# A change to a kernel

A Trainium2 kernel in raw Bass for eight cores. Each change is traced through the code before it is run; then its result is given, and at the end why.

## The inputs

From the reference program:

~~~python
kernel_name = 'mk_sandwich_d1_jaxref_1024_f1374e'
def setup_inputs(seed: int = 0):
    np.random.seed(seed)
    _w = jnp.asarray
    def _L0_attn_setup():
        import math
        import jax, jax.numpy as jnp
        import numpy as np
        D_MODEL = 1024
        N_HEADS = 16
        D_K = D_MODEL // N_HEADS
        EPS = 1e-06
        def _kernel_feats(data, P):
            norm = 1.0 / math.sqrt(math.sqrt(D_K))
            proj = jnp.einsum('bhnd,fd->bhnf', data * norm, P)
            return jax.nn.relu(proj) + 1e-06
        key = jax.random.key(seed)
        ks = jax.random.split(key, 10)
        B, N = (4, 8192)
        s = 1.0 / math.sqrt(D_MODEL)
        inp = {'x': jax.random.normal(ks[0], (B, N, D_MODEL), jnp.float32), 'Wq': jax.random.normal(ks[1], (D_MODEL, D_MODEL), jnp.float32) * s, 'bq': jnp.zeros((D_MODEL,), jnp.float32), 'Wk': jax.random.normal(ks[2], (D_MODEL, D_MODEL), jnp.float32) * s, 'bk': jnp.zeros((D_MODEL,), jnp.float32), 'Wv': jax.random.normal(ks[3], (D_MODEL, D_MODEL), jnp.float32) * s, 'bv': jnp.zeros((D_MODEL,), jnp.float32), 'Wo': jax.random.normal(ks[4], (D_MODEL, D_MODEL), jnp.float32) * s, 'bo': jnp.zeros((D_MODEL,), jnp.float32), 'P': jax.random.normal(ks[5], (D_K, D_K), jnp.float32)}
        return inp
    _L0_attn_in = _L0_attn_setup()
    def _L0_ffn_setup():
        import jax, jax.numpy as jnp
        import numpy as np
        MANT_BITS = 8
        _PWL_X = jnp.linspace(-4.0, 4.0, 33, dtype=jnp.float32)
        _PWL_Y = 0.5 * _PWL_X * (1.0 + jax.lax.erf(_PWL_X / jnp.sqrt(jnp.float32(2.0))))
        def float2fix(x, mantissa_bits):
            s = jnp.float32(2.0 ** mantissa_bits)
            q = jnp.round(x * s) / s
            return x + jax.lax.stop_gradient(q - x)
        def pwlin_gelu_basic(x, mantissa_bits_in, mantissa_bits_out):
            xq = float2fix(x, mantissa_bits_in)
            y = jnp.interp(xq, _PWL_X, _PWL_Y)
            y = jnp.where(xq > 4.0, xq, jnp.where(xq < -4.0, jnp.float32(0.0), y))
            return float2fix(y, mantissa_bits_out)
        key = jax.random.key(seed)
        k_x, k_w1, k_b1, k_w2, k_b2 = jax.random.split(key, 5)
        dim, ff_dim = (1024, 4096)
        B, S = (32, 512)
        sc1 = 1.0 / np.sqrt(dim)
        sc2 = 1.0 / np.sqrt(ff_dim)
        return {'x': jax.random.normal(k_x, (B, S, dim), dtype=jnp.float32), 'w1': jax.random.uniform(k_w1, (dim, ff_dim), jnp.float32, -sc1, sc1), 'b1': jax.random.uniform(k_b1, (ff_dim,), jnp.float32, -sc1, sc1), 'w2': jax.random.uniform(k_w2, (ff_dim, dim), jnp.float32, -sc2, sc2), 'b2': jax.random.uniform(k_b2, (dim,), jnp.float32, -sc2, sc2)}
    _L0_ffn_in = _L0_ffn_setup()
    _d = {
        "L0_attn_x": _L0_attn_in["x"],
        "L0_attn_Wq": _L0_attn_in["Wq"],
        "L0_attn_bq": _L0_attn_in["bq"],
        "L0_attn_Wk": _L0_attn_in["Wk"],
        "L0_attn_bk": _L0_attn_in["bk"],
        "L0_attn_Wv": _L0_attn_in["Wv"],
        "L0_attn_bv": _L0_attn_in["bv"],
        "L0_attn_Wo": _L0_attn_in["Wo"],
        "L0_attn_bo": _L0_attn_in["bo"],
        "L0_attn_P": _L0_attn_in["P"],
        "L0_ffn_w1": _L0_ffn_in["w1"],
        "L0_ffn_b1": _L0_ffn_in["b1"],
        "L0_ffn_w2": _L0_ffn_in["w2"],
        "L0_ffn_b2": _L0_ffn_in["b2"],
    }
    _x0 = _d["L0_attn_x"]
    _d["L0_attn_x"] = jax.random.normal(jax.random.fold_in(jax.random.key(seed), 1), (32, 2048, 1024), dtype=_x0.dtype)
    del _x0
    return _d
~~~

## The kernel

This version passes the check below. Parts that the changes do not touch are left out, as marked.

~~~python
import contextlib
import numpy as np
import ml_dtypes
import concourse.bass as bass
import concourse.mybir as mybir
from concourse.bass_utils import run_bass_kernel_spmd
F32 = mybir.dt.float32
BF16 = mybir.dt.bfloat16
I32 = mybir.dt.int32
AF = mybir.ActivationFunctionType
ALU = mybir.AluOpType
BFNP = ml_dtypes.bfloat16
B, N, D, H, DK, FF = 32, 2048, 1024, 16, 64, 4096
NCORES = 8
BCORE = B // NCORES
NT = BCORE * N // 128
NBLK = NT // 2
NQ = 8
LAG = 3
CNORM = float(DK ** -0.25)
EPS_LN = 1e-5
EPS_ATT = 1e-6
MAGIC = 49152.0
class Prog:
    ENGS = ("T", "V", "S", "G", "Y")
    def __init__(self, nc, es):
        self.nc, self.es = nc, es
        self.sem, self.count = {}, {}
        self.ops = {e: [] for e in self.ENGS}
        self.seen = {e: {} for e in self.ENGS}
        for e in ("T", "V", "S", "G"):
            self.semaphore(e)
    def semaphore(self, name):
        if name not in self.sem:
            self.sem[name] = self.es.enter_context(self.nc.semaphore("s_" + name))
            self.count[name] = 0
        return self.sem[name]
    def emit(self, eng, fn, waits, sig, step, own):
        sem = self.semaphore(sig) if sig else None
# ... lines 40 to 53 left out
        def run(h):
            for s, v in (todo[:-1] if own else todo):
                h.wait_ge(s, v)
            ins = fn(h)
            if own and todo:
                ins.wait_op(todo[-1][0], todo[-1][1], "sem-ge")
            if sem is not None:
                ins.then_inc(sem, step)
        self.ops[eng].append(run)
        return tok
    def V(self, fn, *waits, own=True):
        return self.emit("V", fn, waits, "V", 1, own)
    def S(self, fn, *waits, own=True):
        return self.emit("S", fn, waits, "S", 1, own)
    def G(self, fn, *waits):
        return self.emit("G", fn, waits, "G", 1, True)
    def T(self, fn, *waits, sig=False):
        return self.emit("T", fn, waits, "T" if sig else None, 1, False)
    def dma(self, eng, sig, out, in_, *waits):
        return self.emit(eng, lambda h: h.dma_start(out=out, in_=in_), waits, sig, 16, False)
    def done(self, eng, sig):
        n = self.count[sig]
        s = self.sem[sig]
        self.ops[eng].append(lambda h: h.wait_ge(s, n))
def build_program():
    nc = bass.Bass("TRN2", target_bir_lowering=False)
    def inp(name, shape, dt=F32):
        return nc.dram_tensor(name, shape, dt, kind="ExternalInput").ap()
# ... lines 82 to 99 left out
    yout = nc.dram_tensor("yout", [BCORE, N, D], F32, kind="ExternalOutput").ap()
    qscr = nc.dram_tensor("qscr", [NBLK, 128, 8, 256], BF16).ap()
    mscr = nc.dram_tensor("mscr", [BCORE, 128, 8 * D], BF16).ap()
    w2scr = nc.dram_tensor("w2scr", [128, 32 * D], BF16).ap()
    xtile = [xin[t // 16, (t % 16) * 128:(t % 16) * 128 + 128, :] for t in range(NT)]
    ytile = [yout[t // 16, (t % 16) * 128:(t % 16) * 128 + 128, :] for t in range(NT)]
    es = contextlib.ExitStack()
    with es:
        p = Prog(nc, es)
        base = 16512
        KB = 1024
        def sb(name, kb, cols, dt):
            off = base + int(kb * KB)
            return nc.alloc_sbuf_tensor_at(name, [128, cols], dt, offset=off, align_bytes=32)[:]
# ... lines 114 to 124 left out
        xr = [sb(f"xr{i}", k, D, F32) for i, k in enumerate((128, 132, 136, 140, 156, 160))]
# ... lines 126 to 149 left out
        rr = [sb(f"rr{i}", 112 + 4 * i, D, F32) for i in range(2)]
# ... lines 151 to 165 left out
        junk = sb("junk", 202.5, D, BF16)
# ... lines 167 to 172 left out
        st = sb("st", 206.75, 96, F32)
# ... lines 174 to 176 left out
        c_half, c_q, c_seg, c_mag = (cst[:, k:k + 1] for k in range(4))
        bk = [es.enter_context(nc.psum_tensor(f"bk{i}", [128, 512], F32)) for i in range(8)]
        bk = [b[:] for b in bk]
        psT = bk[4].bitcast(BF16)
        def chunks(ap, n=4):
            return ap.rearrange("p (c j) -> p c j", c=n)
# ... lines 183 to 185 left out
        def load_w(name, k, dst, src, *w):
            return p.dma("Y", f"{name}{k}", seg3(dst, 8)[:, 2 * k:2 * k + 2, :],
                         rows(src)[:, 2 * k:2 * k + 2, :], *w)
        def cast_w(k, dst, src, t_src):
            a, b = (slice((2 * k + i) * D, (2 * k + i + 1) * D) for i in range(2))
            return [p.V(lambda v: v.tensor_copy(out=dst[:, a], in_=src[:, a]), t_src),
                    p.S(lambda s: s.copy(out=dst[:, b], in_=src[:, b]), t_src)]
        for out, src in ((pbf, pbd_d), (idb, idb_d), (bqn, bq_d), (bkn, bk_d)):
            t_c0 = p.dma("Y", "c0", out, src)
        t_x[0] = p.dma("Y", "x0", xr[0], xtile[0])
        t_wk = [load_w("lk", k, wkf, wk_n) for k in range(4)]
        t_x[1] = p.dma("Y", "x1", xr[1], xtile[1])
        t_wv = [load_w("lv", k, wvf, wv_t) for k in range(4)]
        for t in range(2, 4):
            t_x[t] = p.dma("Y", f"x{t}", xr[t], xtile[t])
        t_one = p.V(lambda v: v.memset(one, 1.0))
        t_z = p.V(lambda v: v.memset(sel, 0.0))
        for col, val in ((c_half, -0.5), (c_q, 0.25), (c_seg, -31.5 / 64.0), (c_mag, MAGIC)):
# ... lines 204 to 212 left out
        def ln_stats(t):
            c = 12 * (t % 2)
            s6 = st[:, c:c + 12]
            a = p.V(lambda v: v.bn_stats(out=s6[:, 0:6], in_=xr[t % 4][:, 0:512]), t_x[t], t_mv.get(t - 2))
            b = p.V(lambda v: v.bn_stats(out=s6[:, 6:12], in_=xr[t % 4][:, 512:1024]))
            return b, s6
        def ln_aggr(t, b, s6):
            t_mv[t] = p.V(lambda v: v.bn_aggr(out=mv[:, 2 * t:2 * t + 2], in_=s6), b)
            ve = st[:, 24 + t % 4:25 + t % 4]
            g = p.G(lambda g: g.tensor_scalar(out=ve, in0=mv[:, 2 * t + 1:2 * t + 2], scalar1=1.0,
                                              scalar2=EPS_LN, op0=ALU.mult, op1=ALU.add),
                    t_mv[t], t_rs.get(t - 4))
            t_rs[t] = p.G(lambda g: g.tensor_tensor(out=rsA[:, t:t + 1], in0=ve, in1=c_half,
                                                    op=ALU.pow), g, t_cst)
        t_tp, t_te = {}, {}
        def ln_apply(t):
            t_xn[t] = p.V(lambda v: v.tensor_scalar(
                out=xn[t % 2], in0=xr[t % 4], scalar1=mv[:, 2 * t:2 * t + 1],
                scalar2=rsA[:, t:t + 1], op0=ALU.subtract, op1=ALU.mult),
                t_mv[t], t_rs[t], t_tp.get(t - 2))
        def load_x(t):
            t_x[t] = p.dma("Y", f"x{t % 4}", xr[t % 4], xtile[t], t_xn[t - 4])
        t_qmm = {}
        def ln_transpose(t, free):
            for c in range(8):
                tt = p.T(lambda e, c=c: e.transpose(psT[:, c * 128:c * 128 + 128],
                                                    in_=xn[t % 2][:, c * 128:c * 128 + 128],
                                                    identity=idb),
                         *((t_xn[t], free) if c == 0 else ()), sig=(c == 7))
            t_tp[t] = tt
        def ln_evac(t):
            q = (t % 4) * 128
            t_te[t] = p.V(lambda v: v.tensor_copy(out=xnT[(t // 4) % 2][:, :, q:q + 128],
                                                  in_=chunks(psT, 8)),
                          t_tp[t], t_qmm.get(t // 4 - 2))
        def ln_transpose_dma(t):
            q = (t % 4) * 128
            t_te[t] = p.emit("Y", lambda h: h.dma_start_transpose(
                out=xnT[(t // 4) % 2][:, :, q:q + 128], in_=xn[t % 2]),
                (t_xn[t], t_qmm.get(t // 4 - 2)), f"t{t % 2}", 16, False)
            t_tp[t] = t_te[t]
        t_fe = {}
        def fold(name, hf, src, dst, banks, t_src, ev):
            for d in range(8):
                n = hf * 8 + d
                i = banks[n % len(banks)]
                for c in range(4):
                    o = (hf * 4 + c) * D + d * 128
                    tt = p.T(lambda e, o=o, c=c, i=i: e.matmul(
                        bk[i][:, c * 128:c * 128 + 128], lhsT=src[:, o:o + 128], rhs=pbb,
                        start=(c == 0), stop=(c == 3)),
                        *((*t_src[4 * hf:4 * hf + 4], t_pbb, *t_free.get(i, ())) if c == 0 else ()),
                        sig=(c == 3))
                out = dst[:, d * D + hf * 512:d * D + hf * 512 + 512]
                if ev[n % len(ev)] == "S":
                    t_free[i] = [p.S(lambda s, out=out, i=i: s.copy(out=out, in_=bk[i]), tt)]
                else:
                    t_free[i] = [p.V(lambda v, out=out, i=i: v.tensor_copy(out=out, in_=bk[i]), tt)]
                t_fe[name] = [*t_fe.get(name, ())[-1:], *t_free[i]]
# ... lines 272 to 275 left out
        for c in range(8):
            t_bk = p.T(lambda e, c=c: e.matmul(bk[5 + c // 4][:, (c % 4) * 128:(c % 4) * 128 + 128],
                                               lhsT=bkx[:, c * 128:c * 128 + 128], rhs=pbf,
                                               start=True, stop=True),
                       *((t_bkx,) if c == 0 else ()), sig=(c == 7))
        t_bqe = p.V(lambda v: v.tensor_copy(out=bqn, in_=bk[7][:, 0:8]), t_bq)
        for hf in range(2):
            t_bkb = p.V(lambda v, hf=hf: v.tensor_scalar(
                out=bkb[:, hf * 512:hf * 512 + 512], in0=bk[5 + hf], scalar1=EPS_ATT, scalar2=None,
                op0=ALU.add), t_bk)
        ln_aggr(0, *ln_stats(0))
        ln_apply(0)
# ... lines 288 to 299 left out
        for out, src in ((b1s, b1_d), (mskb, mskb_d), (msk16, msk16_d.rearrange("p (c j) -> p c j", j=16))):
            t_c1 = p.dma("Y", "c1", out, src)
        t_sel = p.dma("Y", "c2", sel[0:48], sel_d, t_z)
        t_wq = [load_w("lq", k, wqf, wq_n, *t_wkc[2 * k:2 * k + 2]) for k in range(4)]
        def centre_bo(t_in):
            m = st[:, 90:91]
            r = p.V(lambda v: v.reduce_sum(out=m, in_=bot, axis=mybir.AxisListType.X), t_in)
            r = p.V(lambda v: v.tensor_scalar(out=m, in0=m, scalar1=-1.0 / D, scalar2=None,
                                              op0=ALU.mult), r)
            return p.V(lambda v: v.tensor_scalar(out=bot, in0=bot, scalar1=m, scalar2=None,
                                                 op0=ALU.add), r)
        t_ka, t_kf, t_ve, t_qe, t_kv, t_kve, t_qs = {}, {}, {}, {}, {}, {}, {}
        def k_proj(t):
            for hf in range(2):
                for d in range(8):
                    tt = p.T(lambda e, d=d, hf=hf: e.matmul(
                        bk[hf], lhsT=xnT[(t // 4) % 2][:, d, (t % 4) * 128:(t % 4) * 128 + 128],
                        rhs=wkp[:, d * D + hf * 512:d * D + hf * 512 + 512],
                        start=(d == 0), stop=(d == 7)),
                        *((t_te[t], *t_fe["k"], *t_free[hf]) if d == 0 else ()), sig=(d == 7))
                t_ka[(t, hf)] = p.V(lambda v, hf=hf: v.tensor_tensor(
                    out=kf[t % 2][:, hf * 512:hf * 512 + 512], in0=bk[hf],
                    in1=bkb[:, hf * 512:hf * 512 + 512], op=ALU.add),
                    tt, t_bkb, t_kv.get(t - 2))
                t_free[hf] = [t_ka[(t, hf)]]
        def k_floor(t):
            t_kf[t] = p.V(lambda v: v.tensor_scalar(out=kf[t % 2], in0=kf[t % 2], scalar1=EPS_ATT,
                                                    scalar2=None, op0=ALU.max), t_ka[(t, 1)])
        def v_proj(t):
            for hf in range(2):
                for d in range(8):
                    tt = p.T(lambda e, d=d, hf=hf: e.matmul(
                        bk[2 + hf], lhsT=xnT[(t // 4) % 2][:, d, (t % 4) * 128:(t % 4) * 128 + 128],
                        rhs=wv[:, d * D + hf * 512:d * D + hf * 512 + 512],
                        start=(d == 0), stop=(d == 7)),
                        *((t_te[t], *t_wvc, *t_free[2 + hf]) if d == 0 else ()), sig=(d == 7))
                t_ve[t] = p.S(lambda s, hf=hf: s.copy(out=vt[t % 2][:, hf * 4:hf * 4 + 4, 0:128],
                                                      in_=chunks(bk[2 + hf])), tt, t_kv.get(t - 2))
                t_free[2 + hf] = [t_ve[t]]
        def q_proj(b, c):
            n = b * 8 + c
            bi = c % 2
            for d in range(8):
                tt = p.T(lambda e, d=d: e.matmul(
                    bk[bi], lhsT=wqp[:, d * D + c * 128:d * D + c * 128 + 128],
                    rhs=xnT[b % 2][:, d, :], start=(d == 0), stop=(d == 7)),
                    *((t_te[4 * b + 3], *t_free[bi], *t_fe["q"]) if d == 0 else ()), sig=(d == 7))
            t_qmm[b] = tt
            t_qe[n] = p.S(lambda s: s.activation(out=qst[n % 4], in_=bk[bi], func=AF.Relu,
                                                 bias=bqn[:, c:c + 1]), tt, t_bqe, t_qs.get(n - 4))
            t_free[bi] = [t_qe[n]]
        def q_store(n):
            b, c = divmod(n, 8)
            t_qs[n] = p.dma("Y", f"q{n % 4}", qscr[2 * b:2 * b + 2, :, c, :].rearrange("b p j -> p b j"),
                            qst[n % 4].rearrange("p (b j) -> p b j", b=2), t_qe[n])
        def kv_acc(t):
            s, u = divmod(t, 16)
            for c in range(8):
                b = bk[5 + c // 3]
                o = (c % 3) * 129
                tt = p.T(lambda e, c=c, b=b, o=o: e.matmul(
                    b[:, o:o + 129], lhsT=kf[t % 2][:, c * 128:c * 128 + 128],
                    rhs=vt[t % 2][:, c, 0:129], start=(u == 0 and c % 3 == 0),
                    stop=(u == 15 and c in (2, 5, 7))),
                    *((t_kf[t], t_ve[t], t_cst, t_bkb, *t_kve.get(s - 1, ())) if c == 0 else ()),
                    sig=(c == 7))
            t_kv[t] = tt
        t_mk, t_ks, t_kt, t_ch, t_ms = {}, {}, {}, {}, {}
        def kv_out(s):
            t_kve[s] = []
            for i, n in enumerate((3, 3, 2)):
                t_kve[s].append(p.S(lambda e, i=i, n=n: e.copy(
                    out=kvs[:, 3 * i:3 * i + n, :],
                    in_=bk[5 + i][:, 0:129 * n].rearrange("p (c j) -> p c j", j=129)),
                    t_kv[16 * s + 15], t_mk.get(s - 1), t_bkb))
        def kv_mask(s):
            for c in range(8):
                tt = p.V(lambda v, c=c: v.scalar_tensor_tensor(
                    out=kvb[:, c, :], in0=bvb[:, c * 128:c * 128 + 128], scalar=kvs[:, c, 128:129],
                    in1=kvs[:, c, 0:128], op0=ALU.mult, op1=ALU.add),
                    *t_kve[s], t_kt.get(s - 1), t_c1, t_bvb)
            t_ks[s] = p.V(lambda v: v.tensor_tensor(
                out=ksz[s], in0=msk16, in1=kvs[:, :, 128:129].to_broadcast([128, 8, 16]),
                op=ALU.mult))
            t_mk[s] = p.V(lambda v: v.tensor_tensor(
                out=kvb, in0=kvb, in1=mskb.unsqueeze(1).to_broadcast([128, 8, 128]), op=ALU.mult), tt)
        def kv_transpose(s, free):
            for c in range(8):
                tt = p.T(lambda e, c=c: e.transpose(psT[:, c * 128:c * 128 + 128], in_=kvb[:, c, :],
                                                    identity=idb),
                         *((t_mk[s], free) if c == 0 else ()), sig=(c == 7))
            t_kt[s] = tt
            return p.V(lambda v: v.tensor_copy(out=kvT, in_=psT), tt, t_ms.get((s - 1, 7, "mm")))
        def k_const(s, free):
            for c in range(8):
                tt = p.T(lambda e, c=c: e.matmul(bk[4][0:16, 0:1], lhsT=ksz[s][:, c, :],
                                                 rhs=one[:, 0:1], start=(c == 0), stop=(c == 7)),
                         *((t_ks[s], free) if c == 0 else ()), sig=(c == 7))
            t_ch[s] = p.V(lambda v: v.tensor_scalar(
                out=chs[0:16, s:s + 1], in0=bk[4][0:16, 0:1], scalar1=EPS_ATT, scalar2=EPS_ATT,
                op0=ALU.mult, op1=ALU.add), tt)
            return t_ch[s]
        t_kte = {}
        t_mb = {}
        def m_chunk(s, c, banks, i):
            out = mst[i]
            te = []
            for hf in range(2):
                b = bk[banks[hf]]
                tt = p.T(lambda e, hf=hf, b=b: e.matmul(
                    b, lhsT=kvT[:, c * 128:c * 128 + 128],
                    rhs=wo[:, c * D + hf * 512:c * D + hf * 512 + 512], start=True, stop=True),
                    t_kte[s], *t_wo, *t_free[banks[hf]], sig=True)
                half = out[:, hf * 512:hf * 512 + 512]
                if hf:
                    te.append(p.V(lambda v, b=b, half=half: v.tensor_copy(out=half, in_=b), tt, t_mb.get(i)))
                else:
                    te.append(p.S(lambda e, b=b, half=half: e.copy(out=half, in_=b), tt, t_mb.get(i)))
                t_free[banks[hf]] = te[-1:]
            t_ms[(s, c, "mm")] = tt
            t_mb[i] = t_ms[(s, c, "st")] = p.dma("Y", f"m{i}", mscr[s, :, c * D:c * D + D], out, *te)
        t_wo = []
        def centre_wo(c):
            a = stwo[:, c * D:c * D + D]
            m = st[:, 80 + c:81 + c]
            r = p.V(lambda v: v.reduce_sum(out=m, in_=a, axis=mybir.AxisListType.X), t_wof[c // 2], t_fq)
            r = p.V(lambda v: v.tensor_scalar(out=m, in0=m, scalar1=-1.0 / D, scalar2=None,
                                              op0=ALU.mult), r)
            t_wo[:] = [p.V(lambda v: v.tensor_scalar(out=wo[:, c * D:c * D + D], in0=a, scalar1=m,
                                                     scalar2=None, op0=ALU.add), r)]
        FB = [bk[2], bk[3]]
        HB = [bk[6], bk[7]]
        ACC = [bk[0], bk[1], bk[4], bk[5]]
# ... lines 433 to 435 left out
        t_w1mm, t_k, t_y0, t_y1, t_seg, t_j, t_d, t_p, t_z, t_y = ({} for _ in range(10))
        t_w2mm, t_w2l, t_acc, t_dr, t_fr, t_fi, t_add, t_st, t_sd = ({} for _ in range(9))
        t_jk = {0: None}
        def load_q(J):
            w = t_o[(J - 2, 1)] if J >= 2 else (t_ka[(NT - 1, 1)], t_kv.get(NT - 1))[J]
            n = 8 * (J // 2)
            t_qf[J] = p.dma("Y", f"f{J % 2}", qf[J % 2], qscr[J], w, *(t_qs[n + c] for c in range(4, 8)))
        def load_x2(m, *t_w):
            w = t_add[m - 6] if m >= 6 else (t_xn[NT - 1] if m < 4 else t_qmm[15])
            t_x2l[m] = p.dma("Y", f"x{m % 6}", xr[m % 6], xtile[m], w, *t_w)
        def load_m(s, k):
            w = t_o[(8 * s - 1, 1)] if s else t_ka[(NT - 1, 1)]
            a = slice(2 * k * D, 2 * k * D + 2 * D)
            t_m.setdefault(s, []).append(p.dma("Y", f"msb{k}", msb[:, a], mscr[s][:, a], w,
                                               t_ms[(s, 2 * k, "st")], t_ms[(s, 2 * k + 1, "st")]))
        def load_w2(n, *w):
            o = (n % 16) * 2 * D
            t_w2l[n] = p.dma("Y", f"w{n % 6}", w2r[n % 6], w2scr[:, o:o + 2 * D], t_w2,
                             t_w2mm.get((n - 6) // 2), *w)
        def fr_den(J):
            s = J // 8
            for c in range(8):
                tt = p.T(lambda e, c=c: e.matmul(FB[0][0:16, 0:256], lhsT=ksz[s][:, c, :],
                                                 rhs=qf[J % 2][:, c, :], start=(c == 0), stop=(c == 7)),
                         *((t_qf[J], t_ks[s], *f_free[0]) if c == 0 else ()), sig=(c == 7))
            a = p.V(lambda v: v.tensor_scalar(out=rden[0:16], in0=FB[0][0:16, 0:256],
                                              scalar1=chs[0:16, s:s + 1], scalar2=None, op0=ALU.add),
                    tt, t_ch[s], t_hl.get(J - 1), t_zero)
            f_free[0] = [a]
            b = p.V(lambda v: v.reciprocal(out=rden[0:16], in_=rden[0:16]), a)
            h = p.V(lambda v: v.tensor_copy(out=hilo[0:16], in_=rden[0:16]), b, t_bc.get(J - 1))
            t_hl[J] = p.V(lambda v: v.tensor_tensor(out=hilo[32:48], in0=rden[0:16], in1=hilo[0:16],
                                                    op=ALU.subtract), h)
        def fr_bc(J, k):
            f = (k + 1) % 2
            for i in range(2):
                c = 2 * k + i
                tt = p.T(lambda e, c=c, i=i: e.matmul(
                    FB[f][:, i * 256:i * 256 + 256], lhsT=sel[:, c * 128:c * 128 + 128],
                    rhs=hilo, start=(i == 0), stop=(i == 1)),
                    *((t_hl[J], t_sel, *f_free[f]) if i == 0 else ()), sig=(i == 1))
            t_bc[J] = tt
            t_bc[(J, k)] = tt
        def fr_qn(J, k):
            f = (k + 1) % 2
            a = qf[J % 2][:, 2 * k:2 * k + 2, :]
            t_qn[J] = p.V(lambda v: v.scalar_tensor_tensor(
                out=a, in0=a, scalar=EPS_ATT, in1=chunks(FB[f], 2), op0=ALU.add, op1=ALU.mult),
                t_bc[(J, k)])
            f_free[f] = [t_qn[J]]
        def o_seed(J, s2):
            for hf in range(2):
                f_free[hf] = [p.S(lambda s, hf=hf: s.copy(out=FB[hf], in_=bot[:, hf * 512:hf * 512 + 512]),
                                  t_bo, *f_free[hf], own=False)]
        def acc_seed(j, n):
            hf = n % 2
            t_sd[(j, n)] = p.S(lambda s: s.copy(out=ACC[n], in_=b2t[:, hf * 512:hf * 512 + 512]),
                               t_b2, t_dr.get((j - 1, n)), *t_acc0, own=False)
        def fr_o(J, s2):
            for hf in range(2):
                b = FB[hf]
                for c in range(8):
                    tt = p.T(lambda e, c=c, b=b, hf=hf: e.matmul(
                        b, lhsT=qf[J % 2][:, c, s2 * 128:s2 * 128 + 128],
                        rhs=msb[:, c * D + hf * 512:c * D + hf * 512 + 512],
                        start=False, stop=(c == 7), skip_group_check=True),
                        *((t_qn[J], *t_m[J // 8], *f_free[hf]) if c == 0 else ()), sig=(c == 7))
                t_o[(J, s2, hf)] = tt
            t_o[(J, s2)] = tt
        def fr_sq(J, s2):
            o = 46 + 5 * s2
            col = lambda i: st[:, o + i:o + i + 1]
            for hf in range(2):
                a = p.S(lambda s, hf=hf: s.activation(out=junk[:, hf * 512:hf * 512 + 512], in_=FB[hf],
                                                      func=AF.Square, accum_out=col(hf)),
                        t_o[(J, s2, hf)], t_or.get((J - 1, s2)), t_jk[0], own=False)
            t_jk[0] = t_osq[(J, s2)] = a
            g = p.G(lambda g: g.tensor_tensor(out=col(2), in0=col(0), in1=col(1), op=ALU.add), a)
            g = p.G(lambda g: g.tensor_scalar(out=col(3), in0=col(2), scalar1=1.0 / D, scalar2=EPS_LN,
                                              op0=ALU.mult, op1=ALU.add), g)
            t_or[(J, s2)] = p.G(lambda g: g.tensor_tensor(out=col(4), in0=col(3), in1=c_half,
                                                          op=ALU.pow), g, t_x2.get((J - 1, s2)))
        def fr_x2(J, s2):
            m = 2 * J + s2
            r = st[:, 50 + 5 * s2:51 + 5 * s2]
            for hf in range(2):
                a = xr[m % 6][:, hf * 512:hf * 512 + 512]
                t = p.V(lambda v, a=a, hf=hf: v.scalar_tensor_tensor(
                    out=a, in0=FB[hf], scalar=r, in1=a, op0=ALU.mult, op1=ALU.add),
                    t_or[(J, s2)], t_x2l[m])
                f_free[hf] = [t]
            t_x2[(J, s2)] = t
        def fr_sq2(J, s2):
            m = 2 * J + s2
            o = 56 + 5 * s2
            col = lambda i: st[:, o + i:o + i + 1]
            mean = mv[:, 2 * m:2 * m + 1]
            a = p.S(lambda s: s.activation(out=junk, in_=xr[m % 6], func=AF.Square, accum_out=col(0)),
                    t_x2[(J, s2)], t_x2r.get((J - 1, s2)), t_jk[0], own=False)
            t_jk[0] = a
            b = p.G(lambda g: g.tensor_tensor(out=col(1), in0=mean, in1=mean, op=ALU.mult),
                    t_mv[m], t_x2r.get((J - 1, s2)))
            g = p.G(lambda g: g.tensor_scalar(out=col(2), in0=col(0), scalar1=1.0 / D, scalar2=EPS_LN,
                                              op0=ALU.mult, op1=ALU.add), a)
            g = p.G(lambda g: g.tensor_tensor(out=col(3), in0=col(2), in1=col(1), op=ALU.subtract), g)
            t_x2r[(J, s2)] = p.G(lambda g: g.tensor_tensor(out=col(4), in0=col(3), in1=c_half,
                                                           op=ALU.pow), g, t_xa.get((J - 1, s2)))
        def fr_xn(J, s2):
            m = 2 * J + s2
            mean, r = mv[:, 2 * m:2 * m + 1], st[:, 60 + 5 * s2:61 + 5 * s2]
            t_xa[(J, s2)] = p.V(lambda v: v.tensor_scalar(
                out=xn2, in0=xr[m % 6], scalar1=mean, scalar2=r, op0=ALU.subtract, op1=ALU.mult),
                t_x2r[(J, s2)], t_xt.get((J, 0) if s2 else (J - 1, 1)), t_tp[NT - 1])
        def fr_t(J, s2):
            b = FB[s2].bitcast(BF16)
            for c in range(8):
                tt = p.T(lambda e, c=c: e.transpose(b[:, c * 128:c * 128 + 128],
                                                    in_=xn2[:, c * 128:c * 128 + 128], identity=idb),
                         *((t_xa[(J, s2)], *f_free[s2]) if c == 0 else ()), sig=(c == 7))
            t_xt[(J, s2)] = tt
        def fr_te(J, s2):
            b = FB[s2].bitcast(BF16)
            t_xe[(J, s2)] = p.V(lambda v: v.tensor_copy(
                out=xnF[J % 2][:, :, s2 * 128:s2 * 128 + 128], in_=chunks(b, 8)),
                t_xt[(J, s2)], t_w1mm.get((8 * (J - 2) + 7, 1)), t_kv[NT - 1], t_mk[BCORE - 1])
            f_free[s2] = [t_xe[(J, s2)]]
        def fr_t_dma(J, s2):
            t_xt[(J, s2)] = t_xe[(J, s2)] = p.emit("Y", lambda h: h.dma_start_transpose(
                out=xnF[J % 2][:, :, s2 * 128:s2 * 128 + 128], in_=xn2),
                (t_xa[(J, s2)], t_w1mm.get((8 * (J - 2) + 7, 1)), t_kv[NT - 1], t_mk[BCORE - 1]),
                f"t{s2}", 16, False)
        def ff_w1(g, a):
            j, i = divmod(g, NQ)
            for sub in range(2):
                fc = 4 * i + 2 * a + sub
                for d in range(8):
                    tt = p.T(lambda e, d=d, fc=fc, sub=sub: e.matmul(
                        HB[a][:, sub * 256:sub * 256 + 256],
                        lhsT=w1[:, d * FF + fc * 128:d * FF + fc * 128 + 128], rhs=xnF[j % 2][:, d, :],
                        start=(sub == 0 and d == 0), stop=(sub == 1 and d == 7)),
                        *((t_xe[(j, 0)], t_xe[(j, 1)], t_w1, t_k.get((g - 1, a)), t_kve[BCORE - 1][2])
                          if sub == 0 and d == 0 else ()), sig=(sub == 1 and d == 7))
            t_w1mm[(g, a)] = tt
        def ff_k(g, a):
            i = g % NQ
            for sub in range(2):
                fc = 4 * i + 2 * a + sub
                o = a * 512 + sub * 256
                t_k[(g, a)] = p.S(lambda s, sub=sub, fc=fc, o=o: s.activation(
                    out=kbuf[g % 2][:, o:o + 256], in_=HB[a][:, sub * 256:sub * 256 + 256],
                    func=AF.Identity, scale=256.0, bias=b1s[:, fc:fc + 1]),
                    t_w1mm[(g, a)], t_j.get(g - 2), t_seg.get(g - 2), t_b1s, t_lastm)
        def ff_seg(g):
            t_seg[g] = p.S(lambda s: s.activation(out=segb, in_=kbuf[g % 2], func=AF.Identity,
                                                  scale=1.0 / 64.0, bias=c_seg),
                           t_k[(g, 1)], t_y1.get(g - 1), *t_lastq)
        def ff_y01(g):
            t_y0[g] = p.S(lambda s: s.activation(out=y0b[g % 2], in_=segb, func=AF.Gelu, scale=0.25),
                          t_seg[g], t_z.get(g - 2), t_qmm[15])
            t_y1[g] = p.S(lambda s: s.activation(out=y1b, in_=segb, func=AF.Gelu, scale=0.25,
                                                 bias=c_q), t_p.get(g - 1))
        def ff_j(g):
            t_j[g] = p.V(lambda v: v.tensor_scalar(out=jbi, in0=kbuf[g % 2], scalar1=63,
                                                   scalar2=None, op0=ALU.bitwise_and),
                         t_k[(g, 1)], t_y.get(g - 1), t_qmm[15])
        def ff_d(g):
            t_d[g] = p.V(lambda v: v.tensor_tensor(out=y1b, in0=y1b, in1=y0b[g % 2],
                                                   op=ALU.subtract), t_y1[g])
        def ff_p(g):
            t_p[g] = p.V(lambda v: v.tensor_tensor(out=jbf, in0=jbi, in1=y1b,
                                                   op=ALU.mult), t_d[g], t_j[g])
        def ff_z(g):
            t_z[g] = p.V(lambda v: v.scalar_tensor_tensor(out=jbf, in0=jbf,
                                                          scalar=1.0 / 64.0, in1=y0b[g % 2],
                                                          op0=ALU.mult, op1=ALU.add), t_p[g])
        def ff_y(g):
            t_y[g] = p.V(lambda v: v.tensor_scalar(out=yb[g % 3], in0=jbf, scalar1=MAGIC,
                                                   scalar2=MAGIC, op0=ALU.add, op1=ALU.subtract),
                         t_z[g], t_w2mm.get(g - 3), t_kt[BCORE - 1])
        def ff_w2(q):
            j, i = divmod(q, NQ)
            for n in range(4):
                s2, hf = divmod(n, 2)
                for f in range(4):
                    pr = 2 * q + f // 2
                    tt = p.T(lambda e, f=f, pr=pr, n=n, s2=s2, hf=hf: e.matmul(
                        ACC[n], lhsT=yb[q % 3][:, f * 256 + s2 * 128:f * 256 + s2 * 128 + 128],
                        rhs=w2r[pr % 6][:, (f % 2) * D + hf * 512:(f % 2) * D + hf * 512 + 512],
                        start=False, stop=(i == 7 and f == 3), skip_group_check=True),
                        t_y[q], t_w2l[pr], t_sd[(j, n)], sig=(f == 3 and (n == 3 or i == 7)))
                t_acc[(q, n)] = tt
            t_w2mm[q] = tt
        def fi_drain(j, n):
            s2, hf = divmod(n, 2)
            o = 28 + 9 * s2
            t_dr[(j, n)] = p.V(lambda v: v.scalar_tensor_tensor(
                out=rr[s2][:, hf * 512:hf * 512 + 512], in0=ACC[n], scalar=MAGIC,
                in1=c_mag.to_broadcast([128, 512]), op0=ALU.add, op1=ALU.subtract,
                accum_out=st[:, o + hf:o + hf + 1]),
                t_acc[(8 * j + 7, n)], t_st.get((j - 1, s2)), t_fr.get((j - 1, s2)), own=False)
        def fi_stat(j, s2):
            o = 28 + 9 * s2
            col = lambda i: st[:, o + i:o + i + 1]
            a = p.S(lambda s: s.activation(out=junk, in_=rr[s2], func=AF.Square, accum_out=col(2)),
                    t_dr[(j, 2 * s2 + 1)], t_fr.get((j - 1, s2)), t_jk[0], own=False)
            t_jk[0] = a
            g = p.G(lambda g: g.tensor_tensor(out=col(3), in0=col(0), in1=col(1), op=ALU.add),
                    t_dr[(j, 2 * s2 + 1)], t_fi.get((j - 1, s2)))
            g = p.G(lambda g: g.tensor_scalar(out=col(4), in0=col(3), scalar1=-1.0 / D, scalar2=0.0,
                                              op0=ALU.mult, op1=ALU.add), g)
            g = p.G(lambda g: g.tensor_tensor(out=col(5), in0=col(4), in1=col(4), op=ALU.mult), g)
            h = p.G(lambda g: g.tensor_scalar(out=col(6), in0=col(2), scalar1=1.0 / D, scalar2=EPS_LN,
                                              op0=ALU.mult, op1=ALU.add), a)
            g = p.G(lambda g: g.tensor_tensor(out=col(6), in0=col(6), in1=col(5), op=ALU.subtract), g, h)
            g = p.G(lambda g: g.tensor_tensor(out=col(7), in0=col(6), in1=c_half, op=ALU.pow), g)
            t_fr[(j, s2)] = p.G(lambda g: g.tensor_tensor(out=col(8), in0=col(4), in1=col(7),
                                                          op=ALU.mult), g)
        def fi_norm(j, s2):
            o = 28 + 9 * s2
            t_fi[(j, s2)] = p.S(lambda s: s.activation(
                out=rr[s2], in_=rr[s2], func=AF.Identity, scale=st[:, o + 7:o + 8],
                bias=st[:, o + 8:o + 9]), t_fr[(j, s2)])
        def fi_add(j, s2):
            m = 2 * j + s2
            t_add[m] = p.V(lambda v: v.tensor_tensor(out=rr[s2], in0=rr[s2], in1=xr[m % 6], op=ALU.add),
                           t_fi[(j, s2)])
        def fi_store(j, s2):
            m = 2 * j + s2
            t_st[(j, s2)] = p.dma("Y", f"o{s2}", ytile[m], rr[s2], t_add[m])
        t_wof = {}
        for t in range(NT):
            if t == 0:
                k_proj(0)
                ln_transpose(1, t_te[0])
                ln_evac(1)
                t_wvc = cast_w(0, wv, wvf, t_wv[0])
                t_wvc += cast_w(1, wv, wvf, t_wv[1])
                k_proj(1)
                for k in (2, 3):
                    t_wvc += cast_w(k, wv, wvf, t_wv[k])
                v_proj(0)
                k_floor(0)
                k_floor(1)
                for n in (2, 3):
                    ln_aggr(n, *ln_stats(n))
                for n in (2, 3):
                    ln_apply(n)
                ln_transpose(2, t_te[1])
                ln_evac(2)
                ln_aggr(4, *ln_stats(4))
                load_x(6)
                load_x(7)
                continue
            if t > 1:
                k_proj(t)
                k_floor(t)
            if t == NT - 1:
                t_bo = centre_bo(p.dma("Y", "c4", bot, bo_d.to_broadcast([128, D]), t_qmm[14]))
                load_q(0)
                for k in range(4):
                    load_m(0, k)
            v_proj(t)
            if t == 3:
                t_wqc = [x for k in range(4) for x in cast_w(k, stq, wqf, t_wq[k])]
                for hf in range(2):
                    t_fq = fold("q", hf, stq, wqp, (0, 1, 2, 3), t_wqc, "VS")
            if t == 6:
                t_b1s = p.V(lambda v: v.tensor_scalar(out=b1s, in0=b1s, scalar1=256.0, scalar2=None,
                                                      op0=ALU.mult), t_c1)
            if t == 3:
                t_bvb = p.dma("Y", "c4", bvb, bvb_d)
            if 4 <= t < 8:
                t_wof[t - 4] = load_w("wo", t - 4, stwo, wo_t, *t_wvc)
            s, u = divmod(t, 16)
            s -= 1
# ... lines 711 to 741 left out
            if 16 <= t < 48:
                i, k = divmod(t - 16, 4)
                t_w1 = p.dma("G", "gw1", w1[:, i * FF + k * D:i * FF + k * D + D],
                             w1_d[i * 128:i * 128 + 128, k * D:k * D + D], t_fq, t_fk, *t_wo, *t_wqc)
            if 20 <= t < 52:
                i = t - 20
                t_w2 = p.dma("G", "gw2", w2scr[:, i * D:i * D + D], w2_d[i * 128:i * 128 + 128, :])
        s = BCORE - 1
        n = 8 * (NT // 4 - 1)
        def last_q(c):
            q_proj(NT // 4 - 1, c)
            q_store(n + c)
# ... lines 754 to 798 left out
        fr_te(0, 1)
        t_mend = [t_ms[(s, c, "st")] for c in range(2, 8)]
        t_lastm = t_ms[(s, 7, "mm")]
        t_lastq = [t_qs[8 * 16 - 4 + i] for i in range(4)]
        t_acc0 = [*t_free[0], *t_free[1], *t_free[4], *t_free[5]]
        t_b2 = p.dma("Y", "c3", b2t, b2_d.to_broadcast([128, D]), t_qmm[15])
        for n in range(4, 6):
            load_w2(n, t_lastm, *t_mend, t_mk[s], t_qe[127])
# ... lines 807 to 809 left out
        for g in range(NBLK * NQ + LAG):
            j, i = divmod(g, NQ)
            J = j + 1
            front = J < NBLK
            last = j - 1 if j >= 1 else None
            if front and i == 7 and J + 1 < NBLK:
                load_x2(2 * J + 2)
                load_x2(2 * J + 3)
            if front and i == 4:
                fr_x2(J, 0)
            if g < NBLK * NQ:
                ff_w1(g, 0)
                ff_w1(g, 1)
            if 1 <= g <= NBLK * NQ:
                ff_y01(g - 1)
            if i == (3 if j else 2) and j < NBLK:
                for n in range(4):
                    acc_seed(j, n)
            if g < NBLK * NQ:
                ff_k(g, 0)
            if last is not None and i == 3:
                fi_stat(last, 0)
            if last is not None and i == 4:
                fi_stat(last, 1)
            if front and i == 5:
                fr_sq(J, 1)
            if last is not None and i == 5:
                fi_norm(last, 1)
            if g < NBLK * NQ:
                ff_k(g, 1)
            if front and i == 4:
                o_seed(J, 1)
            if g < NBLK * NQ:
                ff_seg(g)
            if front and i == 2:
                o_seed(J, 0)
            if front and i == 1:
                fr_bc(J, 0)
                fr_bc(J, 1)
            if front and i == 3:
                fr_o(J, 0)
            if 1 <= g <= NBLK * NQ:
                ff_d(g - 1)
            if 1 <= g <= NBLK * NQ:
                ff_p(g - 1)
            if front and i == 1:
                fr_qn(J, 0)
                fr_qn(J, 1)
            if front and i == 5:
                fr_xn(J, 0)
                fr_t_dma(J, 0)
                fr_x2(J, 1)
            if front and i == 6:
                fr_xn(J, 1)
                fr_t_dma(J, 1)
            if last is not None and i == 5:
                fi_add(last, 0)
                fi_store(last, 0)
            if last is not None and i == 6:
                fi_add(last, 1)
                fi_store(last, 1)
            if 1 <= g <= NBLK * NQ:
                ff_z(g - 1)
                ff_y(g - 1)
            if g < NBLK * NQ:
                ff_j(g)
            if front and i == 0:
                fr_den(J)
            if i >= 5 and (J + 1) % 8 == 0 and J + 1 < NBLK:
                load_m((J + 1) // 8, i - 5)
            if i == 0 and J % 8 == 0 and J < NBLK:
                load_m(J // 8, 3)
            if g >= LAG:
                q = g - LAG
                ff_w2(q)
                for n in (2 * q + 6, 2 * q + 7):
                    if n < 16 * NBLK:
                        load_w2(n)
                if q % NQ == NQ - 1:
                    for n in range(4):
                        fi_drain(q // NQ, n)
            if front and i == 1:
                for k in (2, 3):
                    fr_bc(J, k)
                    fr_qn(J, k)
            if front and i == 3:
                fr_sq(J, 0)
            if front and i == 4:
                fr_sq2(J, 0)
                fr_o(J, 1)
            if last is not None and i == 4:
                fi_norm(last, 0)
            if front and i == 5:
                fr_sq2(J, 1)
                if J + 1 < NBLK:
                    load_q(J + 1)
        for s2 in range(2):
            fi_stat(NBLK - 1, s2)
            fi_norm(NBLK - 1, s2)
            fi_add(NBLK - 1, s2)
            fi_store(NBLK - 1, s2)
        p.done("Y", "o0")
        p.done("Y", "o1")
        block = es.enter_context(nc.Block())
        @block.tensor
        def _(h):
            for f in p.ops["T"]:
                f(h)
        @block.vector
        def _(h):
            for f in p.ops["V"]:
                f(h)
        @block.scalar
        def _(h):
            for f in p.ops["S"]:
                f(h)
        @block.gpsimd
        def _(h):
            for f in p.ops["G"]:
                f(h)
        @block.sync
        def _(h):
            for f in p.ops["Y"]:
                f(h)
    return nc
def _host_inputs(inputs):
    f32 = np.float32
    asc = np.ascontiguousarray
    get = lambda n: np.asarray(inputs[n], f32)
    P_ = get("L0_attn_P")
    pbd = np.zeros((128, 128), f32)
    pbd[0:64, 0:64] = P_.T
    pbd[64:128, 64:128] = P_.T
    sel = np.zeros((48, D), f32)
    for h in range(16):
        sel[h, h * 64:h * 64 + 64] = 1.0
        sel[32 + h, h * 64:h * 64 + 64] = 1.0
    mskb = np.zeros((128, 128), f32)
    mskb[0:64, 0:64] = 1.0
    mskb[64:128, 64:128] = 1.0
    msk16 = np.zeros((128, 8, 16), f32)
    for c in range(8):
        msk16[0:64, c, 2 * c] = 1.0
        msk16[64:128, c, 2 * c + 1] = 1.0
    col = lambda a, n: asc(a.reshape(n, 128).T)
    common = {
        "wq_n": asc(get("L0_attn_Wq")), "wk_n": asc(get("L0_attn_Wk")),
        "wv_t": asc(get("L0_attn_Wv").T), "wo_t": asc(get("L0_attn_Wo").T),
        "w1_d": asc(get("L0_ffn_w1")), "w2_d": asc(get("L0_ffn_w2")),
        "pbd_d": pbd,
        "bk_d": col(get("L0_attn_bk"), 8),
        "bq_d": col(get("L0_attn_bq"), 8),
        "bvb_d": asc(np.broadcast_to(get("L0_attn_bv").reshape(1, D), (128, D))),
        "b1_d": col(get("L0_ffn_b1"), 32),
        "bo_d": asc(get("L0_attn_bo").reshape(1, D)),
        "b2_d": asc(get("L0_ffn_b2").reshape(1, D)),
# ... lines 966 to 972 left out
def kernel(**inputs):
    in_maps = _host_inputs(inputs)
    nc = build_program()
    res = run_bass_kernel_spmd(nc, in_maps, core_ids=list(range(NCORES)))
    return np.concatenate([np.asarray(r["yout"]) for r in res.results], axis=0)
~~~

## The check

Each version is built for the chip and then run in the instruction-level simulator with its race detector on. The run must end, and the outputs must be finite and agree with the reference within bounds. A version can fail by a data race, a semaphore race, a deadlock, NaN or inf, wrong values, a read of memory that it has not written, or a refusal by the build. The simulator fills memory that was never written with NaN and refuses most reads of bytes that still belong to an earlier tile.

## Change 1, to the kernel above

~~~diff
--- before.py
+++ after.py
@@ -612,9 +612,9 @@
             t_y[g] = p.V(lambda v: v.tensor_scalar(out=yb[g % 3], in0=jbf, scalar1=MAGIC,
                                                    scalar2=MAGIC, op0=ALU.add, op1=ALU.subtract),
                          t_z[g], t_w2mm.get(g - 3), t_kt[BCORE - 1])
-        def ff_w2(q):
+        def ff_w2(q, ns=range(4)):
             j, i = divmod(q, NQ)
-            for n in range(4):
+            for n in ns:
                 s2, hf = divmod(n, 2)
                 for f in range(4):
                     pr = 2 * q + f // 2
@@ -662,6 +662,36 @@
         def fi_store(j, s2):
             m = 2 * j + s2
             t_st[(j, s2)] = p.dma("Y", f"o{s2}", ytile[m], rr[s2], t_add[m])
+        def fi_last(s2):
+            j = NBLK - 1
+            o = 28 + 9 * s2
+            col = lambda i: st[:, o + i:o + i + 1]
+            half = lambda a, hf: a[:, hf * 512:hf * 512 + 512]
+            for hf in range(2):
+                fi_drain(j, 2 * s2 + hf)
+                a = p.S(lambda s, hf=hf: s.activation(out=half(junk, hf), in_=half(rr[s2], hf),
+                                                      func=AF.Square, accum_out=col(2 + hf)),
+                        t_dr[(j, 2 * s2 + hf)], t_fr.get((j - 1, s2)), t_jk[0], own=False)
+                t_jk[0] = a
+            d = p.V(lambda v: v.tensor_scalar(out=col(4), in0=col(0), scalar1=col(1), scalar2=-1.0 / D,
+                                              op0=ALU.add, op1=ALU.mult),
+                    t_dr[(j, 2 * s2 + 1)], t_fi.get((j - 1, s2)))
+            d = p.V(lambda v: v.tensor_scalar(out=col(5), in0=col(4), scalar1=col(4), scalar2=-EPS_LN,
+                                              op0=ALU.mult, op1=ALU.add), d)
+            d = p.V(lambda v: v.tensor_scalar(out=col(6), in0=col(2), scalar1=col(3), scalar2=1.0 / D,
+                                              op0=ALU.add, op1=ALU.mult), a, d)
+            d = p.V(lambda v: v.tensor_tensor(out=col(6), in0=col(6), in1=col(5), op=ALU.subtract), d)
+            g = p.G(lambda g: g.tensor_tensor(out=col(7), in0=col(6), in1=c_half, op=ALU.pow), d)
+            t_fr[(j, s2)] = p.V(lambda v: v.tensor_tensor(out=col(8), in0=col(4), in1=col(7),
+                                                          op=ALU.mult), g)
+            for hf in range(2):
+                n = p.S(lambda s, hf=hf: s.activation(
+                    out=half(rr[s2], hf), in_=half(rr[s2], hf), func=AF.Identity, scale=col(7),
+                    bias=col(8)), t_fr[(j, s2)])
+                a = p.V(lambda v, hf=hf: v.tensor_tensor(
+                    out=half(rr[s2], hf), in0=half(rr[s2], hf), in1=half(xr[(2 * j + s2) % 6], hf),
+                    op=ALU.add), n)
+                p.dma("Y", f"o{s2}", half(ytile[2 * j + s2], hf), half(rr[s2], hf), a)
         t_wof = {}
         for t in range(NT):
             if t == 0:
@@ -881,11 +911,21 @@
                 load_m(J // 8, 3)
             if g >= LAG:
                 q = g - LAG
-                ff_w2(q)
+                if q < NBLK * NQ - 2:
+                    ff_w2(q, range(4) if q < NBLK * NQ - 3 else range(2))
+                elif q == NBLK * NQ - 2:
+                    ff_w2(q, range(2))
+                    ff_w2(q - 1, range(2, 4))
+                else:
+                    ff_w2(q, range(2))
+                    fi_last(0)
+                    ff_w2(q - 1, range(2, 4))
+                    ff_w2(q, range(2, 4))
+                    fi_last(1)
                 for n in (2 * q + 6, 2 * q + 7):
                     if n < 16 * NBLK:
                         load_w2(n)
-                if q % NQ == NQ - 1:
+                if q % NQ == NQ - 1 and j < NBLK:
                     for n in range(4):
                         fi_drain(q // NQ, n)
             if front and i == 1:
@@ -903,11 +943,6 @@
                 fr_sq2(J, 1)
                 if J + 1 < NBLK:
                     load_q(J + 1)
-        for s2 in range(2):
-            fi_stat(NBLK - 1, s2)
-            fi_norm(NBLK - 1, s2)
-            fi_add(NBLK - 1, s2)
-            fi_store(NBLK - 1, s2)
         p.done("Y", "o0")
         p.done("Y", "o1")
         block = es.enter_context(nc.Block())
~~~

### Trace

1. The hunks.
 - Hunk 1: `ff_w2(q, ns=range(4))` issues a chosen subset of ACC banks (`bk[0], bk[1], bk[4], bk[5]`) for one q.
 - Hunk 2: new `fi_last(s2)`. It touches ACC[2*s2], ACC[2*s2+1], `rr[s2]`, `junk`, `st` columns 28+9*s2 to 36+9*s2, `xr`, `ytile`, the constants `c_half` and `c_mag`, and semaphores T (waited on only), V, S, G, o0 and o1.
 - Hunk 3: the last three q are issued in another order, and the drain gains `and j < NBLK`.
 - Hunk 4: the tail `fi_stat`/`fi_norm`/`fi_add`/`fi_store` loop for block 31 goes.

2. Sizes. BCORE=4, NT=64, NBLK=32, NBLK*NQ=256, LAG=3, so g runs 0..258 and q runs 0..255. First trip: g=3, q=0 takes `ff_w2(0, range(4))`, as before. Middle: q=247 at g=250 has j=31, so `j < NBLK` holds and block 30 is drained normally. Last: q=255 at g=258 has j=32, so the ordinary drain is skipped. The only drains of block 31 are those in `fi_last`: n=0,1 for s2=0 and n=2,3 for s2=1, each once.

3. Is every (q, n) product issued exactly once? q=252 takes range(4). q=253 takes range(2). q=254 takes (254; 0,1), then (253; 2,3). q=255 takes (255; 0,1), `fi_last(0)`, (254; 2,3), (255; 2,3), `fi_last(1)`. Banks 0 and 1 receive 253, 254, 255, and so do banks 4 and 5. All are complete before their drain, with `stop` on q=255, f=3. The sums keep their terms and their order within each bank. The lambda binds `f, pr, n, s2, hf` by default, and `q` is a parameter of its own call.

4. Tokens from split calls. `sig=(f == 3 and (n == 3 or i == 7))`: for q=253 (i=5) and q=254 (i=6) the first call ends at n=1 without a signal, so `t_w2mm[q] = tt` is not a usable token for a while. Who reads it then? `ff_y(g)` reads `t_w2mm.get(g - 3)`, and its largest g is 255, so 252 is the last read. `load_w2(n)` reads `(n - 6) // 2` under `n < 16 * NBLK` = 512. At q=252, n=510 and 511 read t_w2mm[252], a full call; at q=253, n=512 is refused. The partial entries have no reader.

5. Are the delayed operands still in place? `yb[q % 3]`: 253 uses slot 1, 254 slot 2, 255 slot 0; slot 0's last writer, ff_y(255), waits on 252. `w2r[pr % 6]`: pr 506..511 use slots 2,3,4,5,0,1, all distinct, and no load follows 511. Nothing overwrites a delayed operand.

6. Drain waits. `fi_drain(31, n)` waits `t_acc[(255, n)]`. For q=255, i=7, so every n signals at f=3, and both entries exist before each `fi_last` call. While VectorE reads banks 0 and 1, TensorE goes on into banks 4 and 5. The Trainium skill's PSUM page makes collisions a matter of the same bank and quadrant, and these banks differ. When n=0 is drained, TensorE may be writing bank 1, again another bank. No later matmul targets banks 0 or 1.

7. Buffers entering `fi_last`. `rr[s2]` was stored by block 30; the drain waits `t_st.get((30, s2))` and `t_fr.get((30, s2))`, both set during j=31 (i=3..6). Columns 0 and 1 were read by GpSimd in block 30, covered by t_fr. Columns 2 and 3 are now ScalarE accumulator outputs; the squares wait t_fr(30, s2), the end of the GpSimd chain that wrote and read them. `junk` is chained by `t_jk[0]`. Square half 0 reads half 0 of `rr` while drain 1 writes half 1 and column 1: disjoint bytes.

8. Columns 4 to 8. Their old readers are GpSimd (t_fr(30)) and ScalarE's `fi_norm`, which read 7 and 8. The first VectorE statistic waits `t_fi.get((j - 1, s2))`, and the GpSimd `pow` into column 7 waits on the VectorE chain after it. The chain itself passes `d` at every link, and the third op adds `a`, the second square's token. ScalarE's semaphore count at that value includes the first square's increment. Column 36+9 = 45 at most, below the 46 where `fr_sq` begins.

9. Arithmetic. col4 = (c0+c1)·(−1/D) = −mean. col5 = mean² − eps. col6 = (c2+c3)/D − col5 = variance + eps. col7 = col6^(−0.5), as `c_half` is −0.5. col8 = −mean·rstd. The activation gives x·col7 + col8. The old path put `EPS_LN` into the second moment; the result is the same.

10. Operand rules. The new tensor_scalars mix a `[P,1]` fp32 pointer with an immediate; the skill's scalar-operand page takes either kind and lets an fp32 immediate stand beside another scalar. VectorE's drain has one PSUM tensor, unchanged. GpSimd sees only `st` and `c_half` in SBUF. Half-width ACTIVATEs with an accumulator output already occur in `fr_sq`. `half(ytile[...], hf)` slices a 2-D DRAM view, as `mscr[s][:, a]` does.

11. Normalise, add, store. Each norm waits t_fr, a VectorE token issued after VectorE waited for `g`, so col7 is covered through that chain and col8 directly. The add waits `n`; `xr` indices 62%6=2 and 63%6=3 match the removed `fi_add`. Each DMA waits its own half's add, and no later instruction rewrites that half.

12. Two DMAs now share `o{s2}` in flight. Could a wait be met by mixed increments? The skill's DMA page warns of exactly this for intermediate values. The earlier wait for block 30's store precedes these DMAs through drain, norm and add. The only later wait is `p.done`, with the full count including both DMAs, so it needs all 32 increments.

13. Removed waits and deadlock. The removed loop's stores were covered by `p.done`, which still follows. Last-block `fi_stat` cannot also fire: at g=256..258, i is 0,1,2 and `last` acts at 3 and later. TensorE waits on nothing from `fi_last`; VectorE's stall between halves awaits ScalarE and GpSimd, which await only earlier work. The body of `emit` is partly unseen; its `own` and None handling are used as elsewhere.

14. Weighing. No fault was found. The riskiest new access is VectorE's read of banks 0 and 1 while TensorE still works on the block, closed by `t_acc[(8 * j + 7, n)]` with the signal at `i == 7`. Next is the shared store semaphore, closed by the full count in `p.done`. The forecast is a pass.

Verdict before the run: it passes the check (chance of passing: 92 in 100).

### Result

The version passed the check. It also gave the right result on a Trainium2 chip.

## Why change 1 passed

A near version failed with a data race:

~~~text
RaceCondition: Single-core race (core 0)
READ(st_128) without proper synchronization with prior op WRITE(st_128) which is DVE instruction #2524, but this READ is only synchronized with DVE instructions through #2523.
Prior Instruction I-23317 : DVE TensorScalarPtr out=[dt.float32@rr0_100_set:[[1024, 128], [1, 512]], dt.float32@st_128_set+28:[[96, 128], [1, 1]]] in=[dt.float32@bk0_set:[[512, 128], [1, 512]], 49152, dt.float32@cst_131_set+3:[[8, 128], [0, 512]]] op0=AluOpType.add reverse0=False op1=AluOpType.subtract reverse1=False apply_transpose=False is_tensor_scalar_addr=False is_scalar_tensor_tensor=True is_tensor_tensor_scan=False negate_second_output=False  update:S[s_V]++1
[cut]
~~~

From that version to this one:

~~~diff
--- before.py
+++ after.py
@@ -675,5 +675,6 @@
                 t_jk[0] = a
             d = p.V(lambda v: v.tensor_scalar(out=col(4), in0=col(0), scalar1=col(1), scalar2=-1.0 / D,
-                                              op0=ALU.add, op1=ALU.mult), t_fi.get((j - 1, s2)))
+                                              op0=ALU.add, op1=ALU.mult),
+                    t_dr[(j, 2 * s2 + 1)], t_fi.get((j - 1, s2)))
             d = p.V(lambda v: v.tensor_scalar(out=col(5), in0=col(4), scalar1=col(4), scalar2=-EPS_LN,
                                               op0=ALU.mult, op1=ALU.add), d)
~~~

The easiest break is the first new VectorE statistic. It reads `col(0)` and `col(1)`, which the two `fi_drain` calls just before it write through `accum_out` on the same engine.

`t_dr[(j, 2 * s2 + 1)]` in its waits keeps it right. That token belongs to the second drain, and a VectorE count reaching it covers the first drain too.

The near version had only `t_fi.get((j - 1, s2))`, a ScalarE token of block 30, which says nothing about these drains. Its message names the prior write: DVE instruction #2524, I-23317, reading `bk0_set` and writing `st_128_set+28`, which is `col(0)` for `s2 = 0`. The read was ordered only through #2523. The reader is cut off, but it is this `tensor_scalar`: nothing else reads that `col(0)` after the last block's drain, and its wait is the one place that differs.

The deciding rule comes from the message and from the Trainium skill on VectorE: program order on one engine does not make a read-after-write safe, and a `[P,1]` statistic used as the next op's scalar operand is read stale. The skill also says one intervening VectorE op removes the staleness, so on a chip `col(1)` is more exposed than the `col(0)` that the message names. The near version on a chip: not run.

The trace in hindsight. The forecast was right. The deciding line was never closed. Step 8 says "The first VectorE statistic waits `t_fi.get((j - 1, s2))`" and leaves out `t_dr[(j, 2 * s2 + 1)]`, the wait that orders the reads of `col(0)` and `col(1)`. Step 6 covers the drains' own waits, and step 14 ranks other accesses as riskiest.

Step 7 is false in "the GpSimd chain that wrote and read them": in `fi_stat`, column 2 is written by ScalarE (`accum_out=col(2)`); GpSimd only reads it. The wait on `t_fr` still covers it.

Step 13 rests on the left-out part of `emit`. The run settles the doubts over the split `ff_w2` calls, the shared `o{s2}` semaphore and the operand rules; the chip result was also right.

To carry over. When statistics move onto the engine that produces their accumulator outputs, check that the first reader waits on the token of the last producing instruction, because order on VectorE alone does not cover the read.
